# A change to a kernel

A Trainium2 kernel in raw Bass. Each change is traced through the code before it is run; then its result is given, and at the end why.

## The inputs

From the reference program:

~~~python
kernel_name = 'mk_adaln_attn_ffn_d2_seqx_r8_8de148'
~~~

The reference program's inputs, by name, type and shape:

~~~text
x: float32 [16, 128, 128]
cond_1024: float32 [16, 128]
L0_attn_key: float32 [256, 2, 128]
L0_attn_value: float32 [256, 2, 128]
L0_attn_in_proj_weight: float32 [384, 128]
L0_attn_out_weight: float32 [128, 128]
L0_cond2_weight_matrix: float32 [256, 128]
L0_cond2_W_proj: float32 [128, 128]
L0_cond2_b_proj: float32 [128]
L0_ffn_W_fc: float32 [512, 128]
L0_ffn_b_fc: float32 [512]
L0_ffn_A_fc: float32 [16, 128]
L0_ffn_B_fc: float32 [512, 16]
L0_ffn_W_proj: float32 [128, 512]
L0_ffn_b_proj: float32 [128]
L0_ffn_A_proj: float32 [16, 512]
L0_ffn_B_proj: float32 [128, 16]
L1_cond_Wx: float32 [128, 128]
L1_cond_Wh: float32 [128, 128]
L1_cond_b: float32 [128]
L1_attn_w_a: float32 [128, 128]
L1_attn_w_x: float32 [128, 128]
L1_attn_w_out: float32 [128, 64]
L1_attn_mat_v_real: float32 [64, 64]
L1_attn_mat_v_imag: float32 [64, 64]
L1_attn_last_hidden_real: float32 [64]
L1_attn_last_hidden_imag: float32 [64]
L1_cond2_Wxz: float32 [128, 128]
L1_cond2_bxz: float32 [128]
L1_cond2_Whz: float32 [128, 128]
L1_cond2_bhz: float32 [128]
L1_cond2_Wxr: float32 [128, 128]
L1_cond2_bxr: float32 [128]
L1_cond2_Whr: float32 [128, 128]
L1_cond2_bhr: float32 [128]
L1_cond2_Wxh: float32 [128, 128]
L1_cond2_bxh: float32 [128]
L1_cond2_Whh: float32 [128, 128]
L1_cond2_bhh: float32 [128]
L1_cond2_Whq: float32 [128, 128]
L1_cond2_bhq: float32 [128]
L1_ffn_Win: float32 [128, 64]
L1_ffn_bin_: float32 [64]
L1_ffn_W1: float32 [64, 16]
L1_ffn_b1: float32 [64, 16]
L1_ffn_W2: float32 [64, 16]
L1_ffn_b2: float32 [64]
L1_ffn_Wout: float32 [64, 128]
L1_ffn_bout: float32 [128]
~~~

## The kernel

This version passes the check below. Parts that the changes do not touch are left out, as marked.

~~~python
from contextlib import ExitStack
import numpy as np
import concourse.bass as bass
import concourse.mybir as mybir
F32 = mybir.dt.float32
F16 = mybir.dt.float16
BF16 = mybir.dt.bfloat16
I32 = mybir.dt.int32
ACT = mybir.ActivationFunctionType
ALU = mybir.AluOpType
AX = mybir.AxisListType
B, T, D = 16, 128, 128
TOK = B * T
# ... lines 14 to 17 left out
NI = 64
NK = 8
CT = 8
CH = CT * B
NCH = T // CT
TILE = 512
NT = TOK // TILE
HB = B // 2
NEWTON_PER_CHUNK = 3
RSQRT_MAGIC = float(0x5f3759df)
RSQRT_STEPS = 3
QMAX = 127.0
ROUND = 12582912.0
def bc(ap, axis, n):
    v = ap.unsqueeze(axis)
    return v.to_broadcast(list(v.shape[:axis]) + [n] + list(v.shape[axis + 1:]))
def build(nc, d, out):
    with ExitStack() as ctx:
        def sb(name, shape, dt=F32):
            return ctx.enter_context(nc.sbuf_tensor(name, shape, dt))
        def sem(name):
            return ctx.enter_context(nc.semaphore(name))
        psum = ctx.enter_context(nc.psum_tensor("psum", [128, 8, 512], F32))
        bank = [psum[:, i, :] for i in range(8)]
        x_all = sb("x_all", [128, TOK])
        cond = sb("cond", [128, B])
        w_qkv = sb("w_qkv", [128, 3, 128])
        w_o = sb("w_o", [128, 128])
        ident = sb("ident", [128, 128])
        ones = sb("ones", [128, 128])
        kmask = sb("kmask", [128, 8])
        vmask = sb("vmask", [128, 8])
        rep_f = sb("rep_f", [128, CT, 128])
        rep = sb("rep", [128, CT, 128], BF16)
        c2_w = sb("c2_w", [128, 3, 128])
        c2_b = sb("c2_b", [128, 1])
        w_ff = sb("w_ff", [128, 2, F])
        a_ff = sb("a_ff", [R, 128 + F])
# ... lines 56 to 62 stand in the diff
        v_ri = sb("v_ri", [64, 2, 128])
        a_t = sb("a_t", [128, 128])
# ... lines 65 to 71 stand in the diff
        b_in = sb("b_in", [128, 1])
        w1 = sb("w1", [128, NK])
        b1 = sb("b1", [128, NK])
        w2 = sb("w2", [128, NK])
        b2 = sb("b2", [64, 1])
        w_y = sb("w_y", [128, 128])
        b_y = sb("b_y", [128, 1])
# ... lines 79 to 111 left out
        winv = sb("winv", [128, 2])
        w_eff = sb("w_eff", [128, 2, F])
        u_c2 = sb("u_c2", [128, B])
# ... lines 115 to 120 stand in the diff
        c_lo = sb("c_lo", [128, B], F16)
        r_hi = sb("r_hi", [128, B], F16)
        r_lo = sb("r_lo", [128, B], F16)
        h_rnn = sb("h_rnn", [128, 2, CT, B])
        ax = sb("ax", [128, 2, 2, NI])
        ax2 = sb("ax2", [128, 2, 2, NI])
        mag = sb("mag", [128, 2, NI])
        rsq = sb("rsq", [128, 2, NI])
        rsq_t = sb("rsq_t", [128, 2, NI])
        rsq_u = sb("rsq_u", [128, 2, NI])
        root = sb("root", [128, 2, NI])
        den_a = sb("den_a", [128, NI])
        inv_a = sb("inv_a", [128, NI])
        fac_a = sb("fac_a", [128, NI])
        a4 = sb("a4", [128, NI, 4])
# ... lines 136 to 141 stand in the diff
        vinv_r = sb("vinv_r", [128, 128])
        vinv_i = sb("vinv_i", [128, 128])
        g_out = sb("g_out", [128, 2, 3, 128])
        g_r = sb("g_r", [128, B])
        g_z = sb("g_z", [128, B])
        g_omz = sb("g_omz", [128, B])
        g_zh = sb("g_zh", [128, B])
        g_ht = sb("g_ht", [128, B])
        g_p = sb("g_p", [128, B])
        rh = sb("rh", [128, B])
        rh_hi = sb("rh_hi", [128, B], F16)
        rh_lo = sb("rh_lo", [128, B], F16)
        hg = sb("hg", [128, 2, CT, B])
        hg_hi = sb("hg_hi", [128, B], F16)
        hg_lo = sb("hg_lo", [128, B], F16)
# ... lines 157 to 164 stand in the diff
            sem(n) for n in ("c_prod", "c_sum", "c_max", "c_sub", "c_exp", "c_tot", "c_rec", "c_wts"))
        (w_dve, w_pe, w_act) = (sem(n) for n in ("setup_dve", "setup_pe", "setup_act"))
        (s_qin, s_qkv, s_qpar, s_kbd, s_v1, s_v2, s_vs, s_vrep, s_vbd, s_sc, s_pmax, s_psub, s_exp, s_psum, s_prec,
         s_pt, s_ptb, s_pv, s_att, s_attt, s_attc, s_o, s_res) = (sem(n) for n in (
             "s_qin", "s_qkv", "s_qpar", "s_kbd", "s_v1", "s_v2", "s_vs", "s_vrep", "s_vbd", "s_sc", "s_pmax",
             "s_psub", "s_exp", "s_psum", "s_prec", "s_pt", "s_ptb", "s_pv", "s_att", "s_attt", "s_attc", "s_o",
# ... lines 171 to 178 stand in the diff
             "u_mm", "u_cp", "s_init", "s_m", "s_red", "s_s", "y_mm", "x_1", "v_inv", "v_out"))
# ... lines 180 to 187 stand in the diff
            sp.dma_start(x_all[:, :], d["x"]).then_inc(ld_x, 16)
            sp.dma_start(cond[:, :], d["cond"]).then_inc(ld_x, 16)
            for dst, src in ((w_qkv[:, :, :], "w_qkv"), (w_o[:, :], "w_o"), (ident[:, :], "ident"),
                             (kmask[:, :], "kmask"), (vmask[:, :], "vmask"), (rep_f[:, :, :], "rep")):
                sp.dma_start(dst, d[src]).then_inc(ld_att, 16)
            for dst, src in ((a_t[:, :], "a_t"), (a_n[:, :], "a_n")):
                sp.dma_start(dst, d[src]).then_inc(ld_v, 16)
            for dst, src in ((w_ff[:, :, :], "w_ff"), (a_ff[:, :], "a_ff"), (b_ff[:, :], "b_ff"),
# ... lines 196 to 204 stand in the diff
                sp.dma_start(dst, d[src]).then_inc(ld_l1, 16)
            with sp.Fori(0, NCH // 2) as p:
                sp.wait_ge(q_x, p + 1)
# ... lines 208 to 214 stand in the diff
            pool.memset(q_par[:, :, :, :], 0.0).then_inc(zeros_set, 1)
            pool.memset(pt_par[:, :, :, :], 0.0).then_inc(zeros_set, 1)
            pool.memset(vinv_r[:, :], 0.0).then_inc(zeros_set, 1)
            pool.memset(g_out[:, :, :, :], 0.0).then_inc(zeros_set, 1)
            pool.memset(vinv_i[:, :], 0.0).then_inc(zeros_set, 1)
            pool.memset(s_end[:, :, :], 0.0).then_inc(zeros_set, 1)
            pool.wait_ge(ld_att, ATT_LOADS)
            pool.tensor_copy(rep[:, :, :], rep_f[:, :, :]).then_inc(rep_set, 1)
            pool.wait_ge(ld_rec, 16)
            pool.tensor_copy(w_hi[:, :, :], w_rec[:, :, :]).then_inc(split_w, 1)
# ... lines 225 to 233 stand in the diff
            pe.wait_ge(w_dve, 2)
            pe.matmul(bank[7][:, 0:1], ones[:, :], fro[:, 0:1], start=True, stop=True).then_inc(w_pe, 1)
            for t in range(NT):
# ... lines 237 to 239 left out
                pe.matmul(bank[t % 2][:, :], ones[:, :], prod[:, t, :], start=True, stop=True).then_inc(c_sum, 1)
            pe.wait_ge(ld_att, ATT_LOADS)
            pe.wait_ge(w_dve, 7)
            pe.matmul(bank[6][0:2, 0:128], wmax[:, :], ident[:, :], start=True, stop=True).then_inc(w_pe, 1)
# ... lines 244 to 247 left out
            for k in range(FB):
                mm = pe.matmul(bank[5][:, 128 * k:128 * k + 128], a_ff[:, 128 + 128 * k:256 + 128 * k],
# ... lines 250 to 273 left out
            def attention(c, par, last):
# ... lines 275 to 300 left out
                for h in range(2):
                    mm = pe.transpose(bank[5][:, 128 * h:128 * h + 128], probs[:, 8 * h:8 * h + 8, :], ident[:, :])
# ... lines 303 to 306 left out
                for g in range(4):
                    for h in range(2):
                        for o in range(2):
                            mm = pe.matmul(bank[6][32 * g:32 * g + 32, 64 * h:64 * h + 64],
# ... lines 311 to 329 left out
            for t in range(NT):
# ... lines 331 to 342 left out
                for k in range(FB):
                    pe.wait_ge(f_ge, FB * t + k + 1)
                    mm = pe.matmul(bank[6][:, :], w_eff[:, 1, 128 * k:128 * k + 128], g_ff[:, t % 2, k, :],
                                   start=(k == 0), stop=(k == FB - 1))
                mm.then_inc(f_pr, 1)
# ... lines 348 to 364 stand in the diff
                pe.matmul(ps, w_hi[:, w, :], hi, start=False, stop=False, skip_group_check=True)
                lo_ready()
                pe.matmul(ps, w_lo[:, w, :], lo, start=False, stop=False, skip_group_check=True)
# ... lines 368 to 385 stand in the diff
                        hi, lo = (c_hi, c_lo) if start else (r_hi, r_lo)
# ... lines 387 to 452 stand in the diff
        def _(act):
            for t in range(NT):
                act.wait_ge(c_sub, t + 1)
                act.activation(wts[:, TILE * t:TILE * t + TILE], prod[:, t, :], ACT.Exp,
                               scale=float(D) ** -0.5).then_inc(c_exp, 1)
            act.wait_ge(w_pe, 6)
            act.activation(u_c2[:, :], bank[3][:, 0:B], ACT.Gelu, bias=c2_b[:, 0:1]).then_inc(w_act, 1)
            def newton_ev(n):
                act.wait_ge(n_x, n + 1)
                act.activation(xx[:, :, :], bank[7][:, 128:384], ACT.Copy).then_inc(n_ev, 1)
            def attention(c, par, last):
# ... lines 464 to 468 left out
                for o in range(2):
                    src = bank[5][:, 0:256].rearrange("p (h g o s) -> p h g o s", h=2, g=4, o=2)[:, :, :, o, :]
                    dst = pt_par[:, o, :, :].rearrange("p h (g o s) -> p h g o s", g=4, o=2)[:, :, :, o, :]
# ... lines 472 to 483 left out
            attention(NCH - 1, 1, True)
            for t in range(NT):
                for k in range(FB):
                    act.wait_ge(f_fc, FB * t + k + 1)
                    if t >= 2 and k == 0:
# ... lines 489 to 529 stand in the diff
            dve.wait_ge(ld_v, V_LOADS)
            dve.tensor_tensor(dd[:, :], a_n[:, :], a_n[:, :], ALU.mult).then_inc(w_dve, 1)
            dve.wait_ge(w_dve, 1)
            dve.tensor_reduce(fro[:, 0:1], dd[:, :], AX.X, ALU.add).then_inc(w_dve, 1)
# ... lines 534 to 683 left out
            dve.tensor_copy(vinv_r[0:64, 0:64], xx[0:64, 1, 0:64]).then_inc(v_inv, 1)
            dve.tensor_copy(vinv_r[64:128, 64:128], xx[64:128, 1, 64:128]).then_inc(v_inv, 1)
            dve.tensor_copy(vinv_i[0:64, 0:64], xx[0:64, 1, 64:128]).then_inc(v_inv, 1)
            dve.tensor_scalar(vinv_i[64:128, 64:128], xx[64:128, 1, 0:64], -1.0, None, ALU.mult).then_inc(v_inv, 1)
            dve.wait_ge(ld_l1, L1_LOADS)
            dve.tensor_copy(h0_3[:, 1:3], h0_ri[:, :]).then_inc(h0_set, 1)
            dve.tensor_scalar(h0_3[:, 0:1], h0_ri[:, 1:2], -1.0, None, ALU.mult).then_inc(h0_set, 1)
            dve.wait_ge(o_mm, 1)
            for h in range(2):
                rows = slice(64 * h, 64 * h + 64)
# ... lines 694 to 737 stand in the diff
                dve.wait_ge(a_fac, c1 + 1)
                dve.tensor_tensor(a4[:, :, 0:4:3], bc(ax[:, 0, 0, :], 2, 2), bc(fac_a[:, :], 2, 2), ALU.mult)
# ... lines 740 to 777 stand in the diff
                        dve.tensor_tensor(rh_hi[:, :], g_r[:, :], before, ALU.mult).then_inc(g_rh16, 1)
                        dve.tensor_tensor(rh[:, :], g_r[:, :], before, ALU.mult).then_inc(g_rh, 1)
                        dve.wait_ge(g_rh, n + 1)
                        dve.tensor_tensor(rh_lo[:, :], rh[:, :], rh_hi[:, :], ALU.subtract).then_inc(g_rlo, 1)
                        dve.wait_ge(g_zs, n + 1)
# ... lines 783 to 810 stand in the diff
                        dve.tensor_tensor(g_p[:, :], g_omz[:, :], g_ht[:, :], ALU.mult).then_inc(g_ps, 1)
# ... lines 812 to 852 stand in the diff
    from concourse.bass_utils import run_bass_kernel_spmd
    a = {k: np.asarray(v) for k, v in inputs.items()}
    cat, col = np.concatenate, lambda v: v.reshape(-1, 1)
    v_re, v_im = a["L1_attn_mat_v_real"], a["L1_attn_mat_v_imag"]
    w_a, w_x = (a[n].reshape(NI, 2, D).transpose(2, 1, 0) for n in ("L1_attn_w_a", "L1_attn_w_x"))
# ... lines 858 to 862 left out
    arrays = {
# ... lines 864 to 873 left out
        "w_ff": np.stack([a["L0_ffn_W_fc"].T, a["L0_ffn_W_proj"].T.reshape(FB, 128, D).transpose(1, 0, 2).reshape(128, F)], 1),
        "a_ff": cat([a["L0_ffn_A_fc"], a["L0_ffn_A_proj"]], 1),
        "b_ff": cat([a["L0_ffn_B_fc"].T, a["L0_ffn_B_proj"].T], 1),
        "bias_ff": cat([a["L0_ffn_b_fc"].reshape(FB, 128).T, col(a["L0_ffn_b_proj"])], 1),
        "c2_w": np.stack([a["L0_cond2_W_proj"], a["L0_cond2_weight_matrix"][:D], a["L0_cond2_weight_matrix"][D:]], 1),
# ... lines 879 to 891 stand in the diff
        "b_in": twice(col(a["L1_ffn_bin_"])),
        "w1": pairs(a["L1_ffn_W1"]),
        "b1": pairs(a["L1_ffn_b1"]),
        "w2": pairs(a["L1_ffn_W2"]),
        "b2": col(a["L1_ffn_b2"]),
# ... lines 897 to 907 left out
~~~

## The check

Each version is built for the chip and then run in the instruction-level simulator with its race detector on. The run must end, and the outputs must be finite and agree with the reference within bounds. A version can fail by a data race, a semaphore race, a deadlock, NaN or inf, wrong values, a read of memory that it has not written, or a refusal by the build. The simulator fills memory that was never written with NaN and refuses most reads of bytes that still belong to an earlier tile. The race detector takes semaphore waits and drains, with what follows from them, as order. Queue order serves between TensorE's matmuls and transposes, except in the row-tile case below; on another engine it does not order a compute instruction's write after an earlier compute instruction's read, whatever the distance. It also counts as data races, when nothing orders them, two engines on one PSUM bank and 32-partition quadrant, reads included; two matmuls from different row tiles of one tiling mode into one bank and quadrant; and two Pool instructions in which different Q7 cores both read or both write the same 16 partitions, the cores being counted from each operand's start partition. A wait on an engine's compute instruction covers its earlier compute instructions. Most reads of SBUF or PSUM bytes last written under another tensor's name are refused, padding included.

## Change 1, to the kernel above

~~~diff
--- before.py
+++ after.py
@@ -56,7 +56,6 @@
         b_ff = sb("b_ff", [R, F + 128])
         bias_ff = sb("bias_ff", [128, FB + 1])
         w_rnn = sb("w_rnn", [128, 128])
-        b_rnn = sb("b_rnn", [1, 128])
         w_rec = sb("w_rec", [128, 4, 128])
         w_ax = sb("w_ax", [128, 4, NI])
         w_out2 = sb("w_out2", [128, 128])
@@ -65,7 +64,7 @@
         a_n = sb("a_n", [128, 128])
         h0_ri = sb("h0_ri", [128, 2])
         w_gx = sb("w_gx", [128, 3, 128])
-        b_gx = sb("b_gx", [2, 3, 128])
+        b_in4 = sb("b_in4", [2, 4, 128])
         w_q = sb("w_q", [128, 128])
         b_q = sb("b_q", [128, 1])
         w_in = sb("w_in", [128, 128])
@@ -115,6 +114,9 @@
         u_pr = sb("u_pr", [128, B])
         logits = sb("logits", [128, 2, TILE])
         g_ff = sb("g_ff", [128, 2, FB, TILE])
+        b_s = sb("b_s", [2, 3, 4, 128], BF16)
+        b_r1 = sb("b_r1", [2, 4, 128])
+        ones_b = sb("ones_b", [2, 128], BF16)
         w_hi = sb("w_hi", [128, 4, 128], F16)
         w_lo = sb("w_lo", [128, 4, 128], F16)
         c_hi = sb("c_hi", [128, B], F16)
@@ -136,6 +138,7 @@
         xc = sb("xc", [128, 2, 3, CT + 1, HB])
         h0_3 = sb("h0_3", [128, 3])
         m3 = sb("m3", [128, NI, 2, 3])
+        u_first = sb("u_first", [128, HB, 2])
         s_w = sb("s_w", [128, HB, 2])
         s_end = sb("s_end", [128, HB, 2])
         s_all = sb("s_all", [128, 2, NI])
@@ -157,8 +160,8 @@
         y_g = sb("y_g", [128, 2 * CH])
         s_ff = sb("s_ff", [128, 2 * CH])
         relu = sb("relu", [128, NK, 2 * CH])
-        w2y = sb("w2y", [128, NK, 128])
-        o_bias = sb("o_bias", [128, 1])
+        w2_d = sb("w2_d", [128, NK, 64])
+        g_s = sb("g_s", [64, 2 * CH])
         ld_x, ld_att, ld_ff, ld_v, ld_rec, ld_l1 = (sem(n) for n in ("ld_x", "ld_att", "ld_ff", "ld_v", "ld_rec", "ld_l1"))
         zeros_set, rep_set, q_setup, h0_set, s_div = (sem(n) for n in ("zeros_set", "rep_set", "q_setup", "h0_set", "s_div"))
         (c_prod, c_sum, c_max, c_sub, c_exp, c_tot, c_rec, c_wts) = (
@@ -171,8 +174,8 @@
              "s_res"))
         (n_t, n_d, n_x, n_ev) = (sem(n) for n in ("n_t", "n_d", "n_x", "n_ev"))
         (f_lg, f_lgc, f_fc, f_ge, f_pr, f_x) = (sem(n) for n in ("f_lg", "f_lgc", "f_fc", "f_ge", "f_pr", "f_x"))
-        (split_w, split_c, r_mm, r_h16, r_h, r_low) = (
-            sem(n) for n in ("split_w", "split_c", "r_mm", "r_h16", "r_h", "r_low"))
+        (split_w, split_b, split_c, r_mm, r_h16, r_h, r_low) = (
+            sem(n) for n in ("split_w", "split_b", "split_c", "r_mm", "r_h16", "r_h", "r_low"))
         (a_mm, a_cp, a_sq, a_mag, a_y, a_yy, a_myy, a_den, a_inv, a_root, a_fac, a_a4, a_xc, a_roll, a_xn, u_mm, u_cp, s_init, s_m, s_red, s_s,
          y_mm, x_1, v_inv, v_out) = (sem(n) for n in (
              "a_mm", "a_cp", "a_sq", "a_mag", "a_y", "a_yy", "a_myy", "a_den", "a_inv", "a_root", "a_fac", "a_a4", "a_xc", "a_roll", "a_xn",
@@ -180,8 +183,8 @@
         (g_rmm, g_zmm, g_cmm, g_rs, g_zs, g_oz, g_hs, g_rh16, g_rh, g_rlo, g_zhs, g_ps, g_h16, g_h, g_hlo) = (
             sem(n) for n in ("g_rmm", "g_zmm", "g_cmm", "g_rs", "g_zs", "g_oz", "g_hs", "g_rh16", "g_rh", "g_rlo",
                              "g_zhs", "g_ps", "g_h16", "g_h", "g_hlo"))
-        (y_pe, y_cp, i_mm, i_cp, q_re, q_mm, q_x, w2_set, o_set, o_mm, o_cp, stored) = (sem(n) for n in (
-            "y_pe", "y_cp", "i_mm", "i_cp", "q_re", "q_mm", "q_x", "w2_set", "o_set", "o_mm", "o_cp", "stored"))
+        (y_pe, y_cp, i_mm, i_cp, q_re, q_mm, q_x, w2_set, o_mm, g_mm, g_cp, stored) = (sem(n) for n in (
+            "y_pe", "y_cp", "i_mm", "i_cp", "q_re", "q_mm", "q_x", "w2_set", "o_mm", "g_mm", "g_cp", "stored"))
         block = ctx.enter_context(nc.Block())
         @block.sync
         def _(sp):
@@ -196,9 +199,9 @@
                              (bias_ff[:, :], "bias_ff"), (c2_w[:, :, :], "c2_w"), (c2_b[:, :], "c2_b")):
                 sp.dma_start(dst, d[src]).then_inc(ld_ff, 16)
             sp.dma_start(w_rec[:, :, :], d["w_rec"]).then_inc(ld_rec, 16)
-            for dst, src in ((w_rnn[:, :], "w_rnn"), (b_rnn[:, :], "b_rnn"), (w_ax[:, :, :], "w_ax"),
+            for dst, src in ((w_rnn[:, :], "w_rnn"), (w_ax[:, :, :], "w_ax"),
                              (w_out2[:, :], "w_out2"), (v_ri[:, :, :], "v_ri"), (h0_ri[:, :], "h0_ri"),
-                             (w_gx[:, :, :], "w_gx"), (b_gx[:, :, :], "b_gx"), (w_q[:, :], "w_q"),
+                             (w_gx[:, :, :], "w_gx"), (b_in4[:, :, :], "b_in4"), (w_q[:, :], "w_q"),
                              (b_q[:, :], "b_q"), (w_in[:, :], "w_in"), (b_in[:, :], "b_in"), (w1[:, :], "w1"),
                              (b1[:, :], "b1"), (w2[:, :], "w2"), (b2[:, :], "b2"), (w_y[:, :], "w_y"),
                              (b_y[:, :], "b_y")):
@@ -208,7 +211,7 @@
                 sp.dma_start(out[:, bass.ds(p * 2 * CH, 2 * CH)],
                              x_all[:, bass.ds(p * 2 * CH, 2 * CH)]).then_inc(stored, 16)
             sp.wait_ge(stored, 16 * (NCH // 2))
-        ATT_LOADS, FF_LOADS, V_LOADS, L1_LOADS = 16 * 6, 16 * 6, 16 * 2, 16 * 18
+        ATT_LOADS, FF_LOADS, V_LOADS, L1_LOADS = 16 * 6, 16 * 6, 16 * 2, 16 * 17
         @block.gpsimd
         def _(pool):
             pool.memset(ones[:, :], 1.0).then_inc(zeros_set, 1)
@@ -225,9 +228,26 @@
             pool.wait_ge(split_w, 1)
             pool.tensor_tensor(w_lo[:, :, :], w_rec[:, :, :], w_hi[:, :, :], ALU.subtract).then_inc(split_w, 1)
             pool.wait_ge(ld_l1, L1_LOADS)
-            for k in range(NK):
-                pool.tensor_scalar(w2y[:, k, :], w_y[:, :], w2[:, k:k + 1], None, ALU.mult).then_inc(w2_set, 1)
+            pool.wait_ge(split_w, 2)
+            for i, half in enumerate((slice(0, 64), slice(64, 128))):
+                if i:
+                    pool.wait_ge(w2_set, 1)
+                pool.tensor_tensor(w2_d[half, :, :], bc(ident[half, half], 1, NK), bc(w2[half, :], 2, 64),
+                                   ALU.mult).then_inc(w2_set, 1)
+            pool.wait_ge(w2_set, 2)
+            pool.memset(ones_b[:, :], 1.0).then_inc(split_b, 1)
+            pool.tensor_copy(b_s[:, 0, :, :], b_in4[:, :, :]).then_inc(split_b, 1)
+            pool.wait_ge(split_b, 2)
+            pool.tensor_tensor(b_r1[:, :, :], b_in4[:, :, :], b_s[:, 0, :, :], ALU.subtract).then_inc(split_b, 1)
+            pool.wait_ge(split_b, 3)
+            pool.tensor_copy(b_s[:, 1, :, :], b_r1[:, :, :]).then_inc(split_b, 1)
+            pool.wait_ge(split_b, 4)
+            pool.tensor_tensor(b_s[:, 2, :, :], b_r1[:, :, :], b_s[:, 1, :, :], ALU.subtract).then_inc(split_b, 1)
         ZEROS = 7
+        FFN_AT = ({0: (1,), 1: (2,), 2: (3, 4), 3: (5, 6), 4: (7,)}, {5: (0,)})
+        RELU_AT = ({0: (5,), 1: (6,), 3: (7,)}, {4: (0,), 5: (1, 2), 6: (3, 4)})
+        def gate(w, par):
+            return bank[2 * par + w % 2][:, CH * (w // 2):CH * (w // 2) + CH]
         @block.tensor
         def _(pe):
             pe.wait_ge(zeros_set, ZEROS)
@@ -348,17 +368,26 @@
             pe.wait_ge(ld_l1, L1_LOADS)
             pe.wait_ge(f_x, NT)
             for k in range(2):
-                pe.matmul(bank[7][:, 128 * k:128 * k + 128], v_ri[:, k, :], w_out2[0:64, :],
-                          start=True, stop=True)
-            pe.matmul(bank[7][:, 256:257], w_y[0:64, :], b2[:, :], start=True, stop=True).then_inc(o_mm, 1)
+                mm = pe.matmul(bank[7][:, 128 * k:128 * k + 128], v_ri[:, k, :], w_out2[0:64, :],
+                               start=True, stop=True)
+            mm.then_inc(o_mm, 1)
             pe.wait_ge(split_w, 2)
-            pe.wait_ge(w2_set, NK)
+            pe.wait_ge(split_b, 5)
+            pe.wait_ge(w2_set, 2)
             pe.wait_ge(split_c, 2)
+            pe.wait_ge(v_out, 6)
+            def bias(ps, w, first):
+                for part in range(3):
+                    pe.matmul(ps, b_s[:, part, w, :], ones_b[:, :], start=(first and part == 0), stop=False,
+                              skip_group_check=True)
             def rnn_in(k, par):
-                pe.matmul(bank[5][:, CH * par:CH * par + CH], w_rnn[:, :], x_all[:, bass.ds(k * CH, CH)],
-                          start=True, stop=False, skip_group_check=True)
-                pe.matmul(bank[5][:, CH * par:CH * par + CH], b_rnn[:, :], ones[0:1, :], start=False, stop=False,
+                ps = bank[5][:, CH * par:CH * par + CH]
+                bias(ps, 3, True)
+                pe.matmul(ps, w_rnn[:, :], x_all[:, bass.ds(k * CH, CH)], start=False, stop=False,
                           skip_group_check=True)
+            def gate_x(w, par, c):
+                pe.matmul(gate(w, par), w_gx[:, w, :], x_all[:, bass.ds(c * CH, CH)], start=False,
+                          stop=False, skip_group_check=True)
             def four(ps, w, hi, lo, hi_ready, lo_ready, done):
                 hi_ready()
                 pe.matmul(ps, w_lo[:, w, :], hi, start=False, stop=False, skip_group_check=True)
@@ -368,18 +397,42 @@
                 pe.matmul(ps, w_hi[:, w, :], lo, start=False, stop=True, skip_group_check=True).then_inc(done, 1)
             def nothing():
                 pass
-            def tick(k, par, rnn, scan, gru, y_, ffn, pair):
-                c1, c2, c3 = k - 1, k - 2, k - 3
+            def scan_ax(par, parts):
+                for i in parts:
+                    h, w = i // 4, i % 4
+                    mm = pe.matmul(bank[4][64 * h:64 * h + 64, NI * w:NI * w + NI], w_ax[:, w, :],
+                                   h_rnn[:, par, :, HB * h:HB * h + HB], start=True, stop=True)
+                    if i == 7:
+                        mm.then_inc(a_mm, 1)
+            def scan_y(par, parts):
+                for i in parts:
+                    h, w = i // 3, i % 3
+                    ps = bank[6][:, 0:CH].rearrange("p (t b) -> p t b", b=B)[:, :, HB * h:HB * h + HB]
+                    rhs = s_all[:, w, :] if w < 2 else xc[:, par, 1, 1:CT + 1, :]
+                    mm = pe.matmul(ps, g_out[:, h, w, :], rhs, start=(i == 0), stop=(i == 5),
+                                   skip_group_check=True)
+                    if i == 5:
+                        mm.then_inc(y_mm, 1)
+            def ffn_g(pair, kks):
+                for kk in kks:
+                    pe.wait_ge(q_re, NK * pair + kk + 1)
+                    mm = pe.matmul(bank[7][0:64, 0:2 * CH], w2_d[:, kk, :], relu[:, kk, :],
+                                   start=(kk == 0), stop=(kk == NK - 1))
+                    if kk == NK - 1:
+                        mm.then_inc(g_mm, 1)
+            def tick(k, par, rnn, front, scan, gru, y_, ffn, pair):
+                c1, c2, c3, c4 = k - 1, k - 2, k - 3, k - 4
+                odd = 1 - par
                 for j in range(CT):
                     if gru:
-                        n = CT * c2 + j
-                        start = isinstance(c2, int) and c2 == 0 and j == 0
-                        cols = slice(CH * par + B * j, CH * par + B * j + B)
+                        n = CT * c3 + j
+                        start = isinstance(c3, int) and c3 == 0 and j == 0
+                        cols = slice(B * j, B * j + B)
                         hi, lo = (c_hi, c_lo) if start else (hg_hi, hg_lo)
-                        four(bank[0][:, cols], 1, hi[:, :], lo[:, :],
+                        four(gate(0, odd)[:, cols], 1, hi[:, :], lo[:, :],
                              nothing if start else lambda: pe.wait_ge(g_h16, n),
                              nothing if start else lambda: pe.wait_ge(g_hlo, n), g_rmm)
-                        four(bank[1][:, cols], 2, hi[:, :], lo[:, :], nothing, nothing, g_zmm)
+                        four(gate(1, odd)[:, cols], 2, hi[:, :], lo[:, :], nothing, nothing, g_zmm)
                     if rnn:
                         m = CT * k + j
                         start = isinstance(k, int) and k == 0 and j == 0
@@ -387,66 +440,66 @@
                         four(bank[5][:, CH * par + B * j:CH * par + B * j + B], 0, hi[:, :], lo[:, :],
                              nothing if start else lambda: pe.wait_ge(r_h16, m),
                              nothing if start else lambda: pe.wait_ge(r_low, m), r_mm)
-                    if gru:
-                        four(bank[2 + par][:, cols], 3, rh_hi[:, :], rh_lo[:, :],
-                             lambda: pe.wait_ge(g_rh16, n + 1), lambda: pe.wait_ge(g_rlo, n + 1), g_cmm)
-                    if scan and j == 0:
+                    if front and j == 0:
                         pe.wait_ge(r_h, CT * c1 + CT)
-                        for h in range(2):
-                            for w in range(4):
-                                mm = pe.matmul(bank[4][64 * h:64 * h + 64, NI * w:NI * w + NI], w_ax[:, w, :],
-                                               h_rnn[:, 1 - par, :, HB * h:HB * h + HB], start=True, stop=True)
-                        mm.then_inc(a_mm, 1)
-                    if y_ and j == 1:
-                        pe.wait_ge(g_h, CT * c3 + CT)
-                        half = 1 - par
-                        pe.matmul(bank[6][:, CH * half:CH * half + CH], w_q[:, :], hg[:, half, :, :],
+                        if not (isinstance(c1, int) and c1 == 0):
+                            pe.wait_ge(u_cp, c1)
+                        scan_ax(odd, (0, 1))
+                    if front and j == 1:
+                        scan_ax(odd, (4, 5))
+                    if y_ and j == 2:
+                        pe.wait_ge(g_h, CT * c4 + CT)
+                        pe.matmul(bank[6][:, CH * par:CH * par + CH], w_q[:, :], hg[:, par, :, :],
                                   start=True, stop=True).then_inc(y_pe, 1)
                     if scan and j == 3:
-                        if isinstance(c1, int) and c1 == 0:
-                            pe.wait_ge(v_inv, 4)
+                        bias(gate(0, par), 0, True)
+                        bias(gate(1, par), 1, True)
+                        bias(gate(2, par), 2, False)
+                    if scan and j == 4:
+                        pe.wait_ge(s_s, c2 + 1)
+                        if y_:
+                            pe.wait_ge(y_cp, c4 + 1)
+                        scan_y(par, (0, 1))
+                    if scan and j == 5:
+                        scan_y(par, (4, 5))
+                    if scan and j == 6:
+                        pe.wait_ge(x_1, c2 + 1)
+                        gate_x(0, par, c2)
+                    if front and j == 7:
+                        pe.wait_ge(a_xc, c1 + 1)
+                        pe.wait_ge(a_roll, c1 + 1)
+                        pe.matmul(bank[4][:, 256:384], vinv_r[:, :], xc[:, odd, 1:3, 0:CT, :],
+                                  start=True, stop=False)
+                    if gru:
+                        four(gate(2, odd)[:, cols], 3, rh_hi[:, :], rh_lo[:, :],
+                             lambda: pe.wait_ge(g_rh16, n + 1), lambda: pe.wait_ge(g_rlo, n + 1), g_cmm)
+                    if front and j == 0:
+                        scan_ax(odd, (2, 3))
+                    if front and j == 1:
+                        scan_ax(odd, (6, 7))
+                    if scan and j == 4:
+                        scan_y(par, (2, 3))
+                    if scan and j == 6:
+                        gate_x(1, par, c2)
+                        gate_x(2, par, c2)
+                    if ffn and par == 1 and j == 3:
+                        pe.wait_ge(y_cp, c4 + 1)
+                        if isinstance(pair, int) and pair > 0:
+                            pe.wait_ge(q_x, pair)
+                        pe.matmul(bank[7][:, 256:512], w_in[:, :], y_g[:, :], start=True, stop=True).then_inc(i_mm, 1)
+                    if ffn:
+                        ffn_g(pair, FFN_AT[par].get(j, ()))
+                    if ffn and par == 0 and j == 5:
+                        pe.wait_ge(g_cp, pair + 1)
+                        pe.matmul(bank[7][:, 256:512], w_y[0:64, :], g_s[:, :], start=True, stop=True).then_inc(q_mm, 1)
+                    if front and j == 7:
                         pe.wait_ge(a_xn, c1 + 1)
-                        x_ri = xc[:, 1 - par, 1:3, 0:CT, :]
-                        x_nr = xc[:, 1 - par, 0:2, 0:CT, :]
-                        pe.matmul(bank[4][:, 256:384], vinv_r[:, :], x_ri, start=True, stop=False)
-                        pe.matmul(bank[4][:, 256:384], vinv_i[:, :], x_nr, start=False, stop=True).then_inc(u_mm, 1)
-                    if ffn and par == 0 and j == 2:
-                        pe.wait_ge(y_cp, c3 + 1)
-                        pe.matmul(bank[6][:, 256:512], w_in[:, :], y_g[:, :], start=True, stop=True).then_inc(i_mm, 1)
-                    if ffn and (par == 0 and j >= 4 or par == 1 and j < 4):
-                        kk = j - 4 if par == 0 else j + 4
-                        pe.wait_ge(q_re, NK * pair + kk + 1)
-                        mm = pe.matmul(bank[7][:, 0:2 * CH], w2y[:, kk, :], relu[:, kk, :],
-                                       start=(kk == 0), stop=(kk == NK - 1))
-                        if kk == NK - 1:
-                            mm.then_inc(q_mm, 1)
-                    if scan and j == 6:
-                        pe.wait_ge(s_s, c1 + 1)
-                        if y_:
-                            pe.wait_ge(y_cp, c3 + 1)
-                        if isinstance(c1, int) and c1 == 0:
-                            pe.wait_ge(v_out, 6)
-                        for h in range(2):
-                            ps = bank[6][:, 0:CH].rearrange("p (t b) -> p t b", b=B)[:, :, HB * h:HB * h + HB]
-                            for w in range(3):
-                                rhs = s_all[:, w, :] if w < 2 else xc[:, 1 - par, 1, 1:CT + 1, :]
-                                mm = pe.matmul(ps, g_out[:, h, w, :], rhs, start=(h == 0 and w == 0),
-                                               stop=(h == 1 and w == 2), skip_group_check=True)
-                        mm.then_inc(y_mm, 1)
-                    if j == CT - 1 and rnn is True and not (isinstance(k, int) and k == NCH - 1):
+                        pe.matmul(bank[4][:, 256:384], vinv_i[:, :], xc[:, odd, 0:2, 0:CT, :],
+                                  start=False, stop=True).then_inc(u_mm, 1)
+                    if j == 7 and rnn is True and not (isinstance(k, int) and k == NCH - 1):
                         pe.wait_ge(r_h, CT * k + CT)
-                        rnn_in(k + 1, 1 - par)
-                    if scan and j == CT - 1:
-                        pe.wait_ge(x_1, c1 + 1)
-                        if gru:
-                            pe.wait_ge(g_oz, CT * c2 + CT)
-                        at = slice(CH * (1 - par), CH * (1 - par) + CH)
-                        for w, at_bank in ((0, 0), (1, 1), (2, 3 - par)):
-                            ps = bank[at_bank][:, at]
-                            pe.matmul(ps, w_gx[:, w, :], x_all[:, bass.ds(c1 * CH, CH)], start=True,
-                                      stop=False, skip_group_check=True)
-                            pe.matmul(ps, b_gx[:, w, :], ones[0:2, :], start=False, stop=False,
-                                      skip_group_check=True)
+                        rnn_in(k + 1, odd)
+            pe.wait_ge(v_inv, 4)
             rnn_in(0, 0)
             run_ticks(pe, tick)
         @block.scalar
@@ -489,41 +542,72 @@
                         act.wait_ge(f_pr, t - 1)
                     act.activation(g_ff[:, t % 2, k, :], bank[2 + k][:, :], ACT.Gelu,
                                    bias=bias_ff[:, k:k + 1]).then_inc(f_ge, 1)
-            def tick(k, par, rnn, scan, gru, y_, ffn, pair):
-                c1, c2, c3 = k - 1, k - 2, k - 3
+            act.wait_ge(ld_l1, L1_LOADS)
+            act.wait_ge(h0_set, 2)
+            def square_step(c1, i):
+                act.wait_ge(a_y, (RSQRT_STEPS + 1) * c1 + i + 1)
+                act.activation(rsq_t[:, :, :], rsq[:, :, :], ACT.Square).then_inc(a_yy, 1)
+            def tick(k, par, rnn, front, scan, gru, y_, ffn, pair):
+                c1, c2, c3, c4 = k - 1, k - 2, k - 3, k - 4
+                odd = 1 - par
                 for j in range(CT):
+                    cols = slice(B * j, B * j + B)
                     if gru:
-                        n = CT * c2 + j
-                        cols = slice(CH * par + B * j, CH * par + B * j + B)
+                        n = CT * c3 + j
                         act.wait_ge(g_rmm, n + 1)
-                        act.activation(g_r[:, :], bank[0][:, cols], ACT.Sigmoid).then_inc(g_rs, 1)
+                        act.activation(g_r[:, :], gate(0, odd)[:, cols], ACT.Sigmoid).then_inc(g_rs, 1)
                         act.wait_ge(g_zmm, n + 1)
-                        act.activation(g_z[:, :], bank[1][:, cols], ACT.Sigmoid).then_inc(g_zs, 1)
-                        act.activation(g_omz[:, :], bank[1][:, cols], ACT.Sigmoid,
+                        act.activation(g_z[:, :], gate(1, odd)[:, cols], ACT.Sigmoid).then_inc(g_zs, 1)
+                        act.activation(g_omz[:, :], gate(1, odd)[:, cols], ACT.Sigmoid,
                                        scale=-1.0).then_inc(g_oz, 1)
                     if rnn:
                         m = CT * k + j
                         act.wait_ge(r_mm, m + 1)
                         ps = bank[5][:, CH * par + B * j:CH * par + B * j + B]
                         act.activation(h_rnn[:, par, j, :], ps, ACT.Tanh).then_inc(r_h, 1)
+                        act.activation(r_hi[:, :], ps, ACT.Tanh).then_inc(r_h16, 1)
+                    if ffn and par == 0 and j == 5:
+                        act.wait_ge(g_mm, pair + 1)
+                        act.activation(g_s[:, :], bank[7][0:64, 0:2 * CH], ACT.Identity,
+                                       bias=b2[:, 0:1]).then_inc(g_cp, 1)
+                    if front and j in (4, 5, 6):
+                        square_step(c1, j - 4)
+                    if front and j == 7:
+                        roll = xc[:, odd, :, 0, :]
+                        if isinstance(c1, int) and c1 == 0:
+                            act.activation(roll, h0_3[:, :].unsqueeze(2).to_broadcast([128, 3, HB]),
+                                           ACT.Copy).then_inc(a_roll, 1)
+                        else:
+                            act.activation(roll, xc[:, par, :, CT, :], ACT.Copy).then_inc(a_roll, 1)
+                        act.wait_ge(a_xc, c1 + 1)
+                        act.activation(xc[:, odd, 0, 1:CT + 1, :], xc[:, odd, 2, 1:CT + 1, :], ACT.Copy,
+                                       scale=-1.0).then_inc(a_xn, 1)
                     if gru:
                         act.wait_ge(g_cmm, n + 1)
-                        act.activation(g_ht[:, :], bank[2 + par][:, cols], ACT.Tanh).then_inc(g_hs, 1)
-                    if scan and j == 0:
+                        act.activation(g_ht[:, :], gate(2, odd)[:, cols], ACT.Tanh).then_inc(g_hs, 1)
+                    if front and j == 1:
                         act.wait_ge(a_mm, c1 + 1)
                         act.activation(ax2[:, :, :, :], bank[4][:, 0:256], ACT.Square).then_inc(a_sq, 1)
+                    if front and j == 2:
                         act.activation(ax[:, :, :, :], bank[4][:, 0:256], ACT.Copy).then_inc(a_cp, 1)
-                    if y_ and j == 1:
-                        half = 1 - par
-                        act.wait_ge(y_pe, c3 + 1)
-                        act.activation(y_g[:, CH * half:CH * half + CH], bank[6][:, CH * half:CH * half + CH],
+                    if y_ and j == 2:
+                        act.wait_ge(y_pe, c4 + 1)
+                        act.activation(y_g[:, CH * par:CH * par + CH], bank[6][:, CH * par:CH * par + CH],
                                        ACT.Identity, bias=b_q[:, 0:1]).then_inc(y_cp, 1)
-                    if ffn and (par == 0 and j >= 4 or par == 1 and j < 4):
-                        kk = j - 4 if par == 0 else j + 4
-                        if kk == 0:
-                            act.wait_ge(i_cp, pair + 1)
-                        act.activation(relu[:, kk, :], s_ff[:, :], ACT.Relu, bias=b1[:, kk:kk + 1],
-                                       scale=w1[:, kk:kk + 1]).then_inc(q_re, 1)
+                    if front and j == 7:
+                        act.wait_ge(u_mm, c1 + 1)
+                        u = bank[4][:, 256:384].rearrange("p (c n) -> p n c", c=2)
+                        act.activation(u_first[:, :, :], u[:, 0:HB, :], ACT.Copy)
+                        act.activation(m3[:, 0:NI - HB, :, 2], u[:, HB:NI, :], ACT.Copy).then_inc(u_cp, 1)
+                    if ffn and par == 1 and j == 4:
+                        act.wait_ge(i_mm, pair + 1)
+                        act.activation(s_ff[:, :], bank[7][:, 256:512], ACT.Identity,
+                                       bias=b_in[:, 0:1]).then_inc(i_cp, 1)
+                        act.wait_ge(i_cp, pair + 1)
+                    if ffn:
+                        for kk in RELU_AT[par].get(j, ()):
+                            act.activation(relu[:, kk, :], s_ff[:, :], ACT.Relu, bias=b1[:, kk:kk + 1],
+                                           scale=w1[:, kk:kk + 1]).then_inc(q_re, 1)
             run_ticks(act, tick)
         @block.vector
         def _(dve):
@@ -694,44 +778,33 @@
                 dve.tensor_copy(g_out[rows, h, 0, :], bank[7][rows, 0:128]).then_inc(v_out, 1)
                 dve.tensor_scalar(g_out[rows, h, 1, :], bank[7][rows, 128:256], -1.0, None, ALU.mult).then_inc(v_out, 1)
                 dve.tensor_copy(g_out[rows, h, 2, :], w_out2[rows, :]).then_inc(v_out, 1)
-            dve.tensor_tensor(o_bias[:, :], bank[7][:, 256:257], b_y[:, :], ALU.add).then_inc(o_set, 1)
-            dve.wait_ge(h0_set, 2)
-            dve.wait_ge(o_set, 1)
-            def rsqrt_guess(c1):
+            def magnitude(c1):
                 dve.wait_ge(a_sq, c1 + 1)
                 dve.tensor_tensor(mag[:, :, :], ax2[:, :, 0, :], ax2[:, :, 1, :], ALU.add).then_inc(a_mag, 1)
+            def rsqrt_guess(c1):
                 dve.wait_ge(a_mag, c1 + 1)
                 dve.tensor_scalar(rsq[:, :, :].bitcast(I32), mag[:, :, :].bitcast(I32), -0.5, RSQRT_MAGIC,
                                   ALU.mult, ALU.add).then_inc(a_y, 1)
-            def rsqrt_step(c1, i):
-                n = RSQRT_STEPS * c1 + i
-                dve.wait_ge(a_y, (RSQRT_STEPS + 1) * c1 + i + 1)
-                dve.tensor_tensor(rsq_t[:, :, :], rsq[:, :, :], rsq[:, :, :], ALU.mult).then_inc(a_yy, 1)
-                dve.wait_ge(a_yy, n + 1)
+            def rsqrt_u(c1, i):
+                dve.wait_ge(a_yy, RSQRT_STEPS * c1 + i + 1)
                 dve.scalar_tensor_tensor(rsq_u[:, :, :], rsq_t[:, :, :], -0.5, mag[:, :, :],
                                          ALU.mult, ALU.mult).then_inc(a_myy, 1)
-                dve.wait_ge(a_myy, n + 1)
+            def rsqrt_y(c1, i):
+                dve.wait_ge(a_myy, RSQRT_STEPS * c1 + i + 1)
                 dve.scalar_tensor_tensor(rsq[:, :, :], rsq_u[:, :, :], 1.5, rsq[:, :, :],
                                          ALU.add, ALU.mult).then_inc(a_y, 1)
-            def scan_inputs(c1, par, first):
-                roll = xc[:, par, :, 0, :]
-                if first:
-                    dve.tensor_copy(roll, h0_3[:, :].unsqueeze(2).to_broadcast([128, 3, HB])).then_inc(a_roll, 1)
-                else:
-                    dve.tensor_copy(roll, xc[:, 1 - par, :, CT, :]).then_inc(a_roll, 1)
+            def scan_inputs(c1, par):
                 dve.wait_ge(a_y, (RSQRT_STEPS + 1) * (c1 + 1))
                 dve.tensor_tensor(root[:, :, :], mag[:, :, :], rsq[:, :, :], ALU.mult).then_inc(a_root, 1)
                 dve.wait_ge(a_root, c1 + 1)
                 dve.wait_ge(a_cp, c1 + 1)
                 dve.tensor_tensor(xc[:, par, 1:3, 1:CT + 1, :].rearrange("p c t b -> p c (t b)"), ax[:, 1, :, :],
                                   bc(root[:, 1, :], 1, 2), ALU.mult).then_inc(a_xc, 1)
-                dve.wait_ge(a_xc, c1 + 1)
-                dve.tensor_scalar(xc[:, par, 0, 1:CT + 1, :], xc[:, par, 2, 1:CT + 1, :], -1.0, None,
-                                  ALU.mult).then_inc(a_xn, 1)
-            def gate_factor(c1):
+            def a_inverse(c1):
                 dve.tensor_scalar(den_a[:, :], mag[:, 0, :], 1.0, None, ALU.add).then_inc(a_den, 1)
                 dve.wait_ge(a_den, c1 + 1)
                 dve.reciprocal(inv_a[:, :], den_a[:, :]).then_inc(a_inv, 1)
+            def gate_factor(c1):
                 dve.wait_ge(a_inv, c1 + 1)
                 dve.tensor_tensor(fac_a[:, :], root[:, 0, :], inv_a[:, :], ALU.mult).then_inc(a_fac, 1)
             def a_quads(c1):
@@ -740,38 +813,34 @@
                 dve.tensor_tensor(a4[:, :, 2], ax[:, 0, 1, :], fac_a[:, :], ALU.mult)
                 dve.scalar_tensor_tensor(a4[:, :, 1], ax[:, 0, 1, :], -1.0, fac_a[:, :],
                                          ALU.mult, ALU.mult).then_inc(a_a4, 1)
-            def scan_start(c1):
-                dve.wait_ge(u_mm, c1 + 1)
-                u = bank[4][:, 256:384].rearrange("p (c n) -> p c n", c=2)
-                dve.tensor_tensor(s_w[:, :, :], s_end[:, :, :], u[:, :, 0:HB].rearrange("p c b -> p b c"),
-                                  ALU.add).then_inc(s_init, 1)
-                dve.tensor_copy(m3[:, 0:NI - HB, :, 2].rearrange("p n c -> p c n"), u[:, :, HB:NI]).then_inc(u_cp, 1)
-                dve.wait_ge(s_init, c1 + 1)
-                dve.wait_ge(a_a4, c1 + 1)
-            def scan_step(c1, j):
-                n = CT * c1 + j
-                if j >= 1:
-                    dve.wait_ge(s_red, n)
-                at = slice(HB * j, HB * j + HB)
+            def scan_start(c2):
+                dve.wait_ge(u_cp, c2 + 1)
+                dve.tensor_tensor(s_w[:, :, :], s_end[:, :, :], u_first[:, :, :], ALU.add).then_inc(s_init, 1)
+                dve.wait_ge(s_init, c2 + 1)
+                dve.wait_ge(a_a4, c2 + 1)
+            def scan_mul(c2, i):
+                if i >= 1:
+                    dve.wait_ge(s_red, CT * c2 + i)
+                at = slice(HB * i, HB * i + HB)
                 dve.tensor_tensor(m3[:, at, :, 0:2], a4[:, at, :].rearrange("p b (c k) -> p b c k", c=2),
                                   bc(s_w[:, :, :], 2, 2), ALU.mult).then_inc(s_m, 1)
-                dve.wait_ge(s_m, n + 1)
-                if j < CT - 1:
-                    if j == 0:
-                        dve.wait_ge(u_cp, c1 + 1)
+            def scan_sum(c2, i):
+                dve.wait_ge(s_m, CT * c2 + i + 1)
+                at = slice(HB * i, HB * i + HB)
+                if i < CT - 1:
                     dve.tensor_reduce(s_w[:, :, :], m3[:, at, :, :], AX.X, ALU.add).then_inc(s_red, 1)
                 else:
                     dve.tensor_reduce(s_end[:, :, :], m3[:, at, :, 0:2], AX.X, ALU.add).then_inc(s_red, 1)
                     dve.tensor_tensor(s_all[:, :, :].rearrange("p c n -> p n c"), m3[:, :, :, 0], m3[:, :, :, 1],
                                       ALU.add).then_inc(s_s, 1)
-                    dve.wait_ge(s_red, n + 1)
-            def tick(k, par, rnn, scan, gru, y_, ffn, pair):
-                c1, c2, c3 = k - 1, k - 2, k - 3
+            def tick(k, par, rnn, front, scan, gru, y_, ffn, pair):
+                c1, c2, c3, c4 = k - 1, k - 2, k - 3, k - 4
+                odd = 1 - par
                 for j in range(CT):
                     if gru:
-                        n = CT * c2 + j
-                        start = isinstance(c2, int) and c2 == 0 and j == 0
-                        before = cond[:, :] if start else hg[:, par, j - 1, :] if j else hg[:, 1 - par, CT - 1, :]
+                        n = CT * c3 + j
+                        start = isinstance(c3, int) and c3 == 0 and j == 0
+                        before = cond[:, :] if start else hg[:, odd, j - 1, :] if j else hg[:, par, CT - 1, :]
                         dve.wait_ge(g_rs, n + 1)
                         if not start:
                             dve.wait_ge(g_h, n)
@@ -783,28 +852,16 @@
                         dve.tensor_tensor(g_zh[:, :], g_z[:, :], before, ALU.mult).then_inc(g_zhs, 1)
                     if rnn:
                         m = CT * k + j
-                        dve.wait_ge(r_h, m + 1)
-                        dve.tensor_copy(r_hi[:, :], h_rnn[:, par, j, :]).then_inc(r_h16, 1)
                         dve.wait_ge(r_h16, m + 1)
                         dve.tensor_tensor(r_lo[:, :], h_rnn[:, par, j, :], r_hi[:, :], ALU.subtract).then_inc(r_low, 1)
-                    if scan:
-                        if j == 1:
-                            rsqrt_step(c1, 0)
-                        if j == 2:
-                            rsqrt_step(c1, 2)
-                        if j == 3:
-                            gate_factor(c1)
-                        if j in (4, 5):
-                            if j == 4:
-                                scan_start(c1)
-                            scan_step(c1, 3 * j - 12)
-                        if j == 6:
-                            scan_step(c1, 6)
-                            scan_step(c1, 7)
-                        if j == 7:
-                            dve.wait_ge(y_mm, c1 + 1)
-                            x1 = x_all[:, bass.ds(c1 * CH, CH)]
-                            dve.tensor_tensor(x1, bank[6][:, 0:CH], x1, ALU.add).then_inc(x_1, 1)
+                    if scan and j == 0:
+                        scan_start(c2)
+                    if scan and j < 4:
+                        scan_mul(c2, 2 * j)
+                    if front and j in (4, 5, 6):
+                        rsqrt_u(c1, j - 4)
+                    if front and j == 7:
+                        gate_factor(c1)
                     if gru:
                         dve.wait_ge(g_hs, n + 1)
                         dve.wait_ge(g_oz, n + 1)
@@ -812,41 +869,46 @@
                         dve.wait_ge(g_ps, n + 1)
                         dve.wait_ge(g_zhs, n + 1)
                         dve.tensor_tensor(hg_hi[:, :], g_p[:, :], g_zh[:, :], ALU.add).then_inc(g_h16, 1)
-                        dve.tensor_tensor(hg[:, par, j, :], g_p[:, :], g_zh[:, :], ALU.add).then_inc(g_h, 1)
+                        dve.tensor_tensor(hg[:, odd, j, :], g_p[:, :], g_zh[:, :], ALU.add).then_inc(g_h, 1)
                         dve.wait_ge(g_h, n + 1)
-                        dve.tensor_tensor(hg_lo[:, :], hg[:, par, j, :], hg_hi[:, :], ALU.subtract).then_inc(g_hlo, 1)
-                    if scan:
-                        if j == 0:
-                            rsqrt_guess(c1)
-                        if j == 1:
-                            rsqrt_step(c1, 1)
-                        if j == 2:
-                            scan_inputs(c1, 1 - par, isinstance(c1, int) and c1 == 0)
-                        if j == 3:
-                            a_quads(c1)
-                        if j in (4, 5):
-                            scan_step(c1, 3 * j - 11)
-                            scan_step(c1, 3 * j - 10)
-                    if ffn and par == 0 and j == 2:
-                        dve.wait_ge(i_mm, pair + 1)
-                        dve.tensor_scalar(s_ff[:, :], bank[6][:, 256:512], b_in[:, 0:1], None,
-                                          ALU.add).then_inc(i_cp, 1)
-                    if ffn and par == 1 and j == 4:
+                        dve.tensor_tensor(hg_lo[:, :], hg[:, odd, j, :], hg_hi[:, :], ALU.subtract).then_inc(g_hlo, 1)
+                    if scan and j < 4:
+                        scan_sum(c2, 2 * j)
+                        scan_mul(c2, 2 * j + 1)
+                    if front and j == 2:
+                        magnitude(c1)
+                    if front and j == 3:
+                        rsqrt_guess(c1)
+                    if scan and j < 4:
+                        scan_sum(c2, 2 * j + 1)
+                    if scan and j == 5:
+                        dve.wait_ge(y_mm, c2 + 1)
+                        x1 = x_all[:, bass.ds(c2 * CH, CH)]
+                        dve.tensor_tensor(x1, bank[6][:, 0:CH], x1, ALU.add).then_inc(x_1, 1)
+                    if front and j in (4, 5, 6):
+                        rsqrt_y(c1, j - 4)
+                    if front and j == 4:
+                        a_inverse(c1)
+                    if front and j == 6:
+                        scan_inputs(c1, odd)
+                    if front and j == 7:
+                        a_quads(c1)
+                    if ffn and par == 0 and j == 6:
                         dve.wait_ge(q_mm, pair + 1)
                         at = bass.ds(pair * 2 * CH, 2 * CH)
-                        dve.scalar_tensor_tensor(x_all[:, at], bank[7][:, 0:2 * CH], o_bias[:, 0:1], x_all[:, at],
+                        dve.scalar_tensor_tensor(x_all[:, at], bank[7][:, 256:512], b_y[:, 0:1], x_all[:, at],
                                                  ALU.add, ALU.add).then_inc(q_x, 1)
             run_ticks(dve, tick)
 def run_ticks(eng, tick):
     def one(k):
-        tick(k, k % 2, k < NCH, 1 <= k <= NCH, 2 <= k <= NCH + 1, 3 <= k <= NCH + 2,
-             4 <= k <= NCH + 3, k // 2 - 2)
-    for k in range(4):
+        tick(k, k % 2, k < NCH, 1 <= k <= NCH, 2 <= k <= NCH + 1, 3 <= k <= NCH + 2, 4 <= k <= NCH + 3,
+             5 <= k <= NCH + 4, (k - 5) // 2)
+    for k in range(5):
         one(k)
-    with eng.Fori(2, NCH // 2 - 1) as i:
-        tick(2 * i, 0, True, True, True, True, True, i - 2)
-        tick(2 * i + 1, 1, True, True, True, True, True, i - 2)
-    for k in range(NCH - 2, NCH + 4):
+    with eng.Fori(0, NCH // 2 - 3) as i:
+        tick(2 * i + 5, 1, True, True, True, True, True, True, i)
+        tick(2 * i + 6, 0, True, True, True, True, True, True, i)
+    for k in range(NCH - 1, NCH + 5):
         one(k)
 def kernel(**inputs):
     import concourse.bacc as bacc
@@ -879,13 +941,13 @@
         "c2_b": col(a["L0_cond2_b_proj"]),
         "w_rec": np.stack([a["L1_cond_Wh"], a["L1_cond2_Whr"].T, a["L1_cond2_Whz"].T, a["L1_cond2_Whh"].T], 1),
         "w_rnn": a["L1_cond_Wx"],
-        "b_rnn": a["L1_cond_b"].reshape(1, D),
         "w_ax": cat([w_a, w_x], 1),
         "w_out2": twice(a["L1_attn_w_out"].T),
         "v_ri": np.stack([cat([v_re, v_re], 1), cat([v_im, v_im], 1)], 1),
         "h0_ri": twice(np.stack([a["L1_attn_last_hidden_real"], a["L1_attn_last_hidden_imag"]], 1)),
         "w_gx": np.stack([a["L1_cond2_Wxr"].T, a["L1_cond2_Wxz"].T, a["L1_cond2_Wxh"].T], 1),
-        "b_gx": np.stack([np.stack([a["L1_cond2_b" + s + g] for g in "rzh"]) for s in "xh"]),
+        "b_in4": np.stack([np.stack([a["L1_cond2_b" + s + g] for g in "rzh"] + [last])
+                           for s, last in (("x", a["L1_cond_b"]), ("h", np.zeros(D, f32)))]),
         "w_q": a["L1_cond2_Whq"].T,
         "b_q": col(a["L1_cond2_bhq"]),
         "w_in": cat([a["L1_ffn_Win"], a["L1_ffn_Win"]], 1),
~~~

### Trace

1. Hunks, in order.
- Tensors: `b_rnn`, `b_gx`, `w2y`, `o_bias` go; `b_in4`, `b_s`, `b_r1`, `ones_b`, `u_first`, `w2_d`, `g_s` come.
- Semaphores: `split_b`, `g_mm`, `g_cp` come; `o_set` and `o_cp` go.
- Loads: `L1_LOADS` becomes 16 * 17.
- Pool: builds `w2_d` and a three-part bf16 split of the biases.
- PE: `bias` in three bf16 matmuls; gates move to banks 0 to 3 by parity; `scan_ax`, `scan_y` and the FFN are spread over steps; FFN output goes to bank 7; a `front` stage is added.
- ACT: takes over `r_hi`, the squares, roll, negation, `u_first`/`m3`, `s_ff` and `g_s`.
- DVE: loses those and re-spreads the scan.
- `run_ticks`: one more pipeline stage. Host arrays: `b_in4`.

2. Loads. The names are w_rnn, w_ax, w_out2, v_ri, h0_ri, w_gx, b_in4, w_q, b_q, w_in, b_in, w1, b1, w2, b2, w_y, b_y: 17, which matches. `b_in4` on the host stacks two rows of four 128-vectors: [2, 4, 128], the tile's shape.

3. Pool. `w2_d[half]`, `ident[half, half]` and `w2[half, :]` all start at partition 0 or all at 64, so within each instruction a core reads and writes the same partitions. The broadcasts are both [64, 8, 64]. Each split step waits for the previous `split_b` value: memset 1, copy 2, subtract 3, copy 4, subtract 5. PE waits `split_b` 5 and `w2_set` 2. Every new operand is written before its read.

4. Ticks. NCH = 16. Ticks 0..4 are unrolled, the loop has i = 0..4 and covers 5..14, and the tail is 15..20. FFN: k = 5, 6 give pair 0; k = 19, 20 give pair 7. The flags are all true in 5..14: rnn k < 16, ffn k >= 5.

5. Scan buffers. At tick k front writes `xc[odd]` for c1. `scan_y` reads `xc[par]` for c2, written one tick earlier. Could ACT's roll read of `xc[par, :, CT]` race with DVE's `scan_inputs` write one tick later? PE waits `a_roll` before u_mm, ACT waits u_mm before `u_cp`, and DVE waits `u_cp` in `scan_start`. Ordered. DVE no longer waits `a_xc` itself, yet its rewrite of `root` is covered by the same chain, since ACT waits `a_xc` first.

6. Rsqrt. `a_y` gains 1 + 3 per chunk. For c1 = 0: guess gives 1, square 0 waits 1, `rsqrt_u` waits `a_yy` 1, `rsqrt_y` waits `a_myy` 1 and gives 2. Square 1 waits 2 at j = 5, after the j = 4 step. `scan_inputs` waits 4 at j = 6, after the third step. No cycle; `rsq_t` is rewritten only after `rsqrt_y` has finished.

7. Bank 4. `scan_ax` waits `u_cp` c1 for c1 > 0, so ACT's reads of 256:384 are finished. The u matmul waits `a_xc`; DVE waited `a_cp` before that, so ACT's reads of 0:256 are finished. Closed.

8. Gate banks. Tick k accumulates into `gate(w, odd)` and seeds `gate(w, par)` at j = 3. Gate 2 shares bank 2*par with gate 0 in disjoint columns; only gate 0's first bias has start, which, as the Trainium skill's PSUM page states, clears the bank's bits and lets a later start-less group overwrite. ACT's read of r against PE's candidate matmuls into the same bank: PE waits `g_rh16`, which DVE gives after `g_rs`. ACT's two z reads precede `g_oz`, which DVE waits before `g_ps`, hence before `g_h16`. Closed.

9. Banks 6 and 7. `scan_y` waits `y_cp` when y is live, and DVE's read raises `x_1`, which PE waits at j = 6. In bank 7, inside the loop the `q_x` wait is not emitted because `pair` is symbolic. Does that leave DVE's read at j = 6 of the even tick against `w_in` at j = 3 of the next? PE waits `g_rlo` and `g_hlo` from later DVE instructions by then, and those cover the read. At k = 19 gru is false, but `pair` is the integer 7 and the wait is emitted. Closed.

10. Bank 5, the RNN. Formerly ACT read it once per step, and DVE made `r_hi` from SBUF. Now:
`act.activation(h_rnn[:, par, j, :], ps, ACT.Tanh).then_inc(r_h, 1)`
`act.activation(r_hi[:, :], ps, ACT.Tanh).then_inc(r_h16, 1)`
Both read bank 5. Within a chunk the next step's `four` waits `r_h16` m, so it follows both reads. `r_hi` itself is rewritten only after `r_mm` m+1, whose matmuls waited `r_low` m, so its SBUF reuse is safe.

11. At the chunk's end the gate is different:
`pe.wait_ge(r_h, CT * k + CT)` then `rnn_in(k + 1, odd)`.
`rnn_in` writes `bank[5][:, CH * odd:...]` over 128 partitions. `r_h` is raised by the first tanh only. Does something else order PE behind the second tanh?
For k = 1..14 front is true: PE has waited `a_roll` c1+1 at j = 7, and ACT's roll is queued after the `r_hi` activation; a wait on it covers the earlier instruction. Ordered there. At k = 15 `rnn_in` is skipped.

12. k = 0: front is `1 <= 0`, false; scan, gru, y_ and ffn are false too. At j = 7 PE issues `four` for m = 7 (waits `r_h16` 7 and `r_low` 7), raising `r_mm` to 8. ACT waits `r_mm` 8, runs the first tanh on bank 5 columns 112:128, raising `r_h` to 8, then starts the second tanh on the same columns, which would raise `r_h16` to 8. PE's only remaining wait is `r_h` 8; then `bias(ps, 3, True)` writes bank 5 columns 128:256. `r_h16` 8 is first waited at tick 1, j = 0, behind `rnn_in` in PE's queue.
The columns are disjoint, but the PSUM page counts bank × quadrant, not address. A TensorE write and a ScalarE read of bank 5 in all four quadrants are unordered, just as the second read is starting.

13. Other places: the FFN lists cover kk 0..7 once each, and each ReLU precedes its matmul; `g_s` is waited through `g_cp`. `u_first` and `m3` column 2 are written before `u_cp`, which `scan_start` waits. No deadlock or missing write was found in the printed lines.

14. Forecast: the first chunk's handover is unprotected in every schedule because the `r_h` wait does not cover the added bank 5 read, while later chunks are saved only by `a_roll`. A PSUM bank conflict between PE and ACT in tick 0 is expected, before any later fault could appear.

Verdict before the run: it fails with a data race (chance of passing: 5 in 100).

### Result

The version failed with a data race.

~~~text
PsumBankConflict: PSUM bank conflict (core 0): PE WRITE(psum) and the earlier Activation READ(psum) both use PSUM bank 5, partitions 0-31, and nothing orders them: the earlier instruction is Activation instruction #149 and engine PE is only synchronized with Activation instructions through #148.
Prior Instruction I-2969 : ACT Activation out=[dt.float16@r_hi_set:[[16, 128], [1, 16]]] in=[dt.float32@psum_set+2672:[[4096, 128], [1, 16]], 0, 1, 0] func=ActivationFunctionType.Tanh  update:S[r_h16]++1
Current Instruction I-867 :  PE Matmult wait:S[r_h]>=8 out=[dt.float32@psum_set+2688:[[4096, 128], [1, 128]]] in=[dt.bfloat16@ones_b_set:[[128, 2], [1, 128]], dt.bfloat16@b_s_set+384:[[1536, 2], [1, 128]]] start_tensor_calc=True stop_tensor_calc=False tile_size=(32, 128) tile_position=(0, 0) 
~~~

## Trying a fix

Steps 10 to 12 found this. PE's Matmult I-867 waits only for `S[r_h]>=8`, which reaches Activation #148. I-2969, #149, still reads bank 5 for `r_hi` and raises `r_h16`. The handover before `rnn_in` must wait for `r_h16` instead.

~~~diff
--- before.py
+++ after.py
@@ -498,5 +498,5 @@
                                   start=False, stop=True).then_inc(u_mm, 1)
                     if j == 7 and rnn is True and not (isinstance(k, int) and k == NCH - 1):
-                        pe.wait_ge(r_h, CT * k + CT)
+                        pe.wait_ge(r_h16, CT * k + CT)
                         rnn_in(k + 1, odd)
             pe.wait_ge(v_inv, 4)
~~~

Each RNN step raises `r_h16` once, so 8 * k + 8 is the end of chunk k. That tanh follows the one that raises `r_h`, so the wait covers both reads of bank 5. ACT reaches it once the last `r_mm` has come, so no cycle arises. The other bank handovers in the printed lines appear closed, including the gates and the scan. What remains is a fault in the new stage or its values that tick 0 hid. Chance of passing: 85 in 100.

The patched version passed the check.

The pass confirms that waiting `r_h16` for `CT * k + CT` orders PE's bank 5 write behind both ACT reads; the patched version was not run on a chip. The patch cures the fault and keeps the whole change. It gives up only the overlap of `rnn_in` with the second tanh, which must not happen on this bank. The printed lines show no other place to mend.

## Why change 1 failed

The rule is that a wait on an engine's compute instruction covers its compute instructions up to the one that raised the count, and no later one; two engines on one PSUM bank and quadrant need order even in disjoint columns. Before the change `r_h` marked ACT's only read of bank 5 in a step, and DVE made `r_hi` from SBUF.

On a chip, the Trainium skill's PSUM page says, such an overlap raises `PSUM_COLLISION`, and colliding reads mostly return wrong data.

The trace in hindsight. Step 12 decided it, and steps 10 and 11 prepared it. Step 11's account of `a_roll` in ticks 1 to 14 agrees with the code: the roll is queued behind the `r_hi` activation at j = 7, and PE waits it in the front block before `rnn_in`. The patched version's pass settles, for the simulator only, the doubts closed in steps 2 to 9 and 13.

Two details are false, though neither changes the verdict. Step 14 says that later chunks are saved only by `a_roll`, but PE also waits `a_xn` at j = 7 before `rnn_in`, and ACT raises it after the `r_hi` activation. Step 3 says that each split step waits for the previous `split_b` value, but the first copy does not wait for the memset's 1; the two touch different tensors, so nothing is lost.

To carry over. When a change adds a second PSUM read after the one that raises a semaphore, check every TensorE wait that frees that bank, the first chunk included, where later stages' waits are absent.
